# A change to a kernel

A Trainium2 kernel in raw Bass. Each change is traced through the code before it is run; then its result is given, and at the end why.

## The inputs

From the reference program:

~~~python
kernel_name = 'mk_adj_preln_d4_adj_r2_2c6823'
~~~

The reference program's inputs, by name, type and shape:

~~~text
x: float32 [4096, 256]
adj: float32 [4096, 4096]
L0_gnn_weightr: float32 [256, 256]
L0_gnn_weightd: float32 [256, 256]
L0_gnn_bias: float32 [256]
L1_gnn_W: float32 [256, 256]
L1_gnn_b: float32 [256]
L2_gnn_W: float32 [256, 256]
L2_gnn_b: float32 [256]
L3_gnn_W: float32 [256, 256]
L3_gnn_b: float32 [256]
~~~

## The kernel

This version passes the check below.

~~~python
import concourse.bass as bass
from concourse import mybir
from contextlib import ExitStack
P = 128
N = 4096
C = 256
T = N // P
KT = C // P
CHUNK = 512
CT = CHUNK // P
NCH = N // CHUNK
STREAMED = 3
STAGES = 3
BURST = 6
LENGTHS = (6, 8, 10, 12, 12, 12, 18, 22, 24, 30)
H_BOUND = C ** 0.5
G_SCALE = 2.0 ** 15 / H_BOUND
LN_EPS = 1e-5
LEAK = 0.01
F32 = mybir.dt.float32
F16 = mybir.dt.float16
F8 = mybir.dt.float8e4
I32 = mybir.dt.int32
ALU = mybir.AluOpType
ACT = mybir.ActivationFunctionType
AX = mybir.AxisListType
def plan_partials():
    halves = [(ch, 0) for ch in range(STREAMED, NCH)] + [(ch, 1) for ch in reversed(range(STREAMED, NCH))]
    units = [(ch, c, n) for (ch, c), n in zip(halves[-len(LENGTHS):], LENGTHS)]
    bursts, u, at = [], 0, 0
    for j in range(T):
        there = 2 * (j // 2) + 2
        steps = []
        while len(steps) < BURST and u < len(units) and at < min(units[u][2], there):
            steps.append((u, at))
            at += 1
        if u < len(units) and at == units[u][2]:
            u, at = u + 1, 0
        bursts.append(steps)
    assert u == len(units)
    return units, bursts
def build(nc, x_in, adj, wr, wd, b0, w1t, b1, w2t, b2, w3, b3, out):
    ctx = ExitStack()
    with ctx:
        def sb(name, shape, dt):
            return ctx.enter_context(nc.sbuf_tensor(name, shape, dt))
        def sem(name):
            return ctx.enter_context(nc.semaphore(name))
        x_dram = nc.dram_tensor("x_between_layers", (N, C), F32, kind="Internal").ap()
        g_dram = nc.dram_tensor("g_next", (NCH, P, CT * 2 * C), F16, kind="Internal").ap()
        units, bursts = plan_partials()
        first_left = {(ch, c): n for ch, c, n in units}
        partial_dram = nc.dram_tensor("partial_sums", (len(units), P, CHUNK), F32, kind="Internal").ap()
        a8 = sb("a8", [P, T, N], F8)
        g = sb("g", [P, T, 2, C], F16)
        arena = sb("arena", [P, 4 * (N // 2)], F32)
        stage = arena[:, 0:STAGES * (N // 2)].rearrange("p (s n) -> p s n", s=STAGES)
        def part(first, words):
            return arena[:, first:first + words]
        CW = CT * C
        pooledT = part(0, 2 * CW).rearrange("p (b k n) -> p b k n", b=2, k=KT)
        x = part(2 * CW, 2 * CW).rearrange("p (b t c) -> p b t c", b=2, t=CT)
        update = part(4 * CW, CW).rearrange("p (t c) -> p t c", t=CT)
        gfull = part(5 * CW, CW).rearrange("p (t c) -> p t c", t=CT)
        g_out = part(6 * CW, CW).bitcast(F16).rearrange("p (t s c) -> p t s c", t=CT, s=2)
        partial_out = part(6 * CW, CW).rearrange("p (b n) -> p b n", b=2)
        partial_in = part(7 * CW, CW).rearrange("p (k n) -> p k n", k=KT)
        diag = part(7 * CW, CW).bitcast(F16).rearrange("p (b t m n) -> p b t m n", b=2, t=CT, m=2)
        slots = sb("slots", [P, 6, KT, C], F32)
        y0 = slots[:, 0]
        x_pairs = slots[:, 1:3]
        w_in = slots[:, 3:5]
        hT = slots[:, 5].rearrange("p a c -> p (a c)").rearrange("p (k b n) -> p k b n", k=KT, b=2)
        w_proj = slots[:, 0:4]
        bias = slots[:, 4:6].rearrange("p s a c -> p (s a) c")
        ident = sb("ident", [P, P], F32)
        rowsum = sb("rowsum", [P, T, 2], F32)
        deg1 = sb("deg1", [P, T], F32)
        deg = sb("deg", [P, T], F32)
        deg_hi = sb("deg_hi", [P, T], F16)
        deg_hi32 = sb("deg_hi32", [P, T], F32)
        deg_lo32 = sb("deg_lo32", [P, T], F32)
        dinv1 = sb("dinv1", [P, T], F32)
        dinv = sb("dinv", [P, T], F32)
        out_scale = sb("out_scale", [P, 4, T], F32)
        g_scale = sb("g_scale", [P, 4, T], F32)
        wmax_part = sb("wmax_part", [P, 1], F32)
        wmax = sb("wmax", [P, 2], F32)
        stats = sb("stats", [P, CT, 6], F32)
        mv = sb("mv", [P, CT, 2], F32)
        radicand = sb("radicand", [P, CT], F32)
        root = sb("root", [P, CT], F32)
        y0_scale = sb("y0_scale", [P, 2], F32)
        ln_scale = sb("ln_scale", [P, CT], F32)
        newton_a = sb("newton_a", [P, T], F32)
        newton_b = sb("newton_b", [P, T], F32)
        bank = [ctx.enter_context(nc.psum_tensor(f"bank{k}", [P, CHUNK], F32)) for k in range(8)]
        def acc(ch):
            k = 2 * ((ch + 1) % 2)
            return bank[k], bank[k + 1]
        def acc_streamed(ch):
            return bank[2 * ch], bank[2 * ch + 1]
        def y_of(ch, q):
            return bank[4 + 2 * ((ch + 1) % 2) + q // 2][:, (q % 2) * C:(q % 2 + 1) * C]
        partial_bank, input_bank = bank[6], bank[7]
        w_in_loaded = sem("w_in_loaded")
        bias_in = sem("bias_in")
        proj_in = sem("proj_in")
        x_pair_in = [sem("x_pair_in0"), sem("x_pair_in1")]
        stage_in = [sem(f"stage_in{s}") for s in range(STAGES)]
        partial_copied = sem("partial_copied")
        partial_stored = [sem("partial_stored0"), sem("partial_stored1")]
        partial_loaded = sem("partial_loaded")
        partial_added = sem("partial_added")
        partial_summed = sem("partial_summed")
        x_in_sb = [sem("x_in_sb0"), sem("x_in_sb1")]
        x_stored = [sem("x_stored0"), sem("x_stored1")]
        g_spilled = sem("g_spilled")
        g_in = [sem(f"g_in{k}") for k in range(NCH)]
        ident_made = sem("ident_made")
        wmax_part_made = sem("wmax_part_made")
        wmax_made = sem("wmax_made")
        diag_added = sem("diag_added")
        a8_made = sem("a8_made")
        streamed = sem("streamed")
        h_made = sem("h_made")
        hT_done = sem("hT_done")
        hT_copied = sem("hT_copied")
        y0_done = sem("y0_done")
        g0_made = sem("g0_made")
        proj_ident_made = sem("proj_ident_made")
        acc_done = sem("acc_done")
        group_used = sem("group_used")
        diag_patched = sem("diag_patched")
        pooled_made = sem("pooled_made")
        y_done = sem("y_done")
        y_read = sem("y_read")
        tanh_in = sem("tanh_in")
        tanh_done = sem("tanh_done")
        gfull_made = sem("gfull_made")
        hi_made = sem("hi_made")
        g_made = sem("g_made")
        x_made = sem("x_made")
        diag_made = sem("diag_made")
        waits_past = sem("waits_past")
        dve_step = sem("dve_step")
        pool_step = sem("pool_step")
        block = ctx.enter_context(nc.Block())
        x_in_pairs = x_in.rearrange("(i b p) c -> i p b c", p=P, b=2)
        def chunks_of(a):
            return a.rearrange("(n t p) c -> n p t c", p=P, t=CT)
        def partials_up_to(ch):
            return sum(1 for uch, _, _ in units if uch <= ch)
        copied_behind = {j: [] for j in range(T)}
        for j, steps in enumerate(bursts):
            for u, at in steps:
                if at == units[u][2] - 1:
                    copied_behind[min(j + 3, T - 1)].append(u)
        def wait_past(eng, sem_, value):
            eng.wait_ge(sem_, value)
            if not isinstance(value, int):
                eng.sem_inc(waits_past, 1)
        @block.sync
        def _(sp):
            for k, w in enumerate((wr, wd)):
                sp.dma_start(w_in[:, k], w.rearrange("(k p) n -> p k n", p=P)).then_inc(w_in_loaded, 16)
            for i in range(2):
                sp.dma_start(x_pairs[:, i], x_in_pairs[i]).then_inc(x_pair_in[i], 16)
            def load_blocks(m, blocks, first):
                for k in range(2 * blocks):
                    if not (first and k < STAGES):
                        sp.wait_ge(a8_made, m * 6 + (k + 1 - STAGES))
                    sp.dma_start(stage[:, k % STAGES, :],
                                 adj[bass.ds((m * 3 + k // 2) * P, P), (k % 2) * (N // 2):(k % 2 + 1) * (N // 2)]) \
                        .then_inc(stage_in[k % STAGES], 16)
            load_blocks(0, 3, True)
            with nc.sync.Fori(1, T // 3) as m:
                load_blocks(m, 3, False)
            load_blocks(T // 3, T % 3, False)
            sp.wait_ge(a8_made, 2 * T)
            for b in range(2):
                sp.dma_start(x[:, b], chunks_of(x_in)[b]).then_inc(x_in_sb[b], 16)
            sp.wait_ge(y0_done, T // 2)
            for l, b in enumerate((b0, b1, b2, b3)):
                sp.dma_start(bias[:, l, :], b.rearrange("(a c) -> a c", a=1).to_broadcast([P, C])) \
                    .then_inc(bias_in, 16)
            for k, w in enumerate((w1t, w2t, w3)):
                sp.dma_start(w_proj[:, k + 1], w.rearrange("(k p) n -> p k n", p=P)).then_inc(proj_in, 16)
            def after_chunk(layer, ch, b, src, src_ch):
                n = ch + layer * NCH
                sp.wait_ge(x_made, n + 1)
                sp.dma_start(chunks_of(x_dram if layer < 3 else out)[ch], x[:, b]).then_inc(x_stored[b], 16)
                if layer < 3:
                    sp.wait_ge(g_made, n + 1)
                    sp.dma_start(g_dram[ch], g_out.rearrange("p t s c -> p (t s c)")).then_inc(g_spilled, 16)
                if src is not None:
                    sp.wait_ge(x_stored[b], (ch - b) * 8 + (16 + layer * (NCH // 2) * 16))
                    sp.dma_start(x[:, b], chunks_of(src)[src_ch]).then_inc(x_in_sb[b], 16)
            for ch in range(NCH):
                after_chunk(0, ch, ch % 2, x_in if ch < NCH - 2 else x_dram, (ch + 2) % NCH)
            for layer in range(1, 4):
                src = x_dram
                with nc.sync.Fori(0, NCH // 2 - 1) as pair:
                    for b in range(2):
                        after_chunk(layer, pair * 2 + b, b, src, pair * 2 + (b + 2))
                for b in range(2):
                    after_chunk(layer, NCH - 2 + b, b, x_dram if layer < 3 else None, b)
            for b in range(2):
                sp.wait_ge(x_stored[b], 16 * 4 * (NCH // 2))
        @block.gpsimd
        def _(pool):
            pool.memset(ident[:, :], 0.0).then_inc(pool_step, 1)
            pool.wait_ge(pool_step, 1)
            pool.affine_select(out=ident[:, :], in_=ident[:, :], compare_op=ALU.not_equal, fill=1.0,
                               base=0, pattern=[[-1, P]], channel_multiplier=1).then_inc(ident_made, 1)
            pool.wait_ge(wmax_part_made, 1)
            pool.partition_all_reduce(wmax[:, 0:1], wmax_part[:, 0:1], P,
                                      bass.bass_isa.ReduceOp.max).then_inc(wmax_made, 1)
            pool.wait_ge(ident_made, 1)
            for j in range(T):
                pool.wait_ge(a8_made, 2 * j + 2)
                at = a8[:, j, j * P:(j + 1) * P]
                pool.tensor_tensor(at, at, ident[:, :], ALU.add, saturate=False).then_inc(diag_added, 1)
                for u in copied_behind[j]:
                    pool.wait_ge(partial_copied, u + 1)
                    pool.dma_start(partial_dram[u], partial_out[:, u % 2, :]).then_inc(partial_stored[u % 2], 16)
            def load_partials(ch):
                for u, (uch, c, _) in enumerate(units):
                    if uch == ch:
                        pool.wait_ge(partial_stored[u % 2], 16 * (u // 2 + 1))
                        pool.dma_start(partial_in[:, c, :], partial_dram[u]).then_inc(partial_loaded, 16)
            def add_partials(ch):
                pool.wait_ge(partial_loaded, 16 * partials_up_to(ch))
                pool.wait_ge(pooled_made, 2 * (ch + 1))
                for c in range(KT):
                    if (ch, c) in first_left:
                        at = pooledT[:, ch % 2, c, :]
                        pool.tensor_tensor(at, at, partial_in[:, c, :], ALU.add).then_inc(partial_added, 1)
                if ch + 1 < NCH:
                    pool.wait_ge(partial_added, partials_up_to(ch))
                    load_partials(ch + 1)
            def patch_diagonal(layer, ch):
                if layer == 0 and ch < STREAMED:
                    pool.wait_ge(streamed, T)
                else:
                    pool.wait_ge(acc_done, layer * NCH + ch + 1 - STREAMED)
                for j in range(ch * CT, (ch + 1) * CT):
                    at = a8[:, j, j * P:(j + 1) * P]
                    last = pool.tensor_tensor(at, at, ident[:, :], ALU.subtract if layer == 0 else ALU.add,
                                              saturate=False)
                last.then_inc(diag_patched, 1)
            def bring_back(layer, k):
                group = g[:, k * CT:(k + 1) * CT].rearrange("p t s c -> p (t s c)")
                if k < NCH - 1:
                    pool.wait_ge(group_used, layer * (NCH - 1) + k + 1)
                    pool.wait_ge(g_spilled, 16 * (layer * NCH + k + 1))
                    pool.dma_start(group, g_dram[k]).then_inc(g_in[k], 16)
                else:
                    pool.wait_ge(acc_done, (layer + 1) * NCH - STREAMED)
                    pool.wait_ge(g_made, (layer + 1) * NCH)
                    pool.dma_start(group, g_out.rearrange("p t s c -> p (t s c)")).then_inc(g_in[k], 16)
            load_partials(STREAMED)
            for layer in range(3):
                for ch in range(NCH - 1):
                    if layer == 0 and ch >= STREAMED:
                        add_partials(ch)
                    if layer < 2:
                        patch_diagonal(layer, ch)
                for k in range(NCH - 1):
                    if layer == 0 and k == NCH - 2:
                        add_partials(NCH - 1)
                    bring_back(layer, k)
                if layer < 2:
                    patch_diagonal(layer, NCH - 1)
                bring_back(layer, NCH - 1)
        @block.tensor
        def _(pe):
            def transpose_h(i):
                pe.wait_ge(h_made, i + 1)
                for k in range(KT):
                    for b in range(2):
                        last = nc.tensor.transpose(input_bank[:, (k * 2 + b) * P:(k * 2 + b + 1) * P],
                                                   x_pairs[:, i % 2, b, k * P:(k + 1) * P], ident[:, :])
                last.then_inc(hT_done, 1)
            def input_product(i):
                pe.wait_ge(hT_copied, i + 1)
                for b in range(2):
                    for k in range(KT):
                        last = nc.tensor.matmul(input_bank[:, b * C:(b + 1) * C], hT[:, k, b, :],
                                                w_in[:, i // (T // 4), k, :],
                                                start=(k == 0), stop=(k == KT - 1))
                last.then_inc(y0_done, 1)
            def pool_half(bank_, ch, c, j, first, last):
                for s in range(2):
                    done = nc.tensor.matmul(bank_[:, :], g[:, j, s, c * P:(c + 1) * P],
                                            a8[:, j, ch * CHUNK:(ch + 1) * CHUNK],
                                            start=(first and s == 0), stop=(last and s == 1))
                return done
            def pool_block(banks, ch, j, last_block=True):
                for c in range(KT):
                    done = pool_half(banks[c], ch, c, j, j == 0, last_block and j == T - 1)
                return done
            def partial_burst(steps):
                for u, j in steps:
                    ch, c, n = units[u]
                    if j == 0 and u > 0:
                        pe.wait_ge(partial_copied, u)
                    done = pool_half(partial_bank, ch, c, j, j == 0, j == n - 1)
                    if j == n - 1:
                        done.then_inc(partial_summed, 1)
            pe.wait_ge(ident_made, 1)
            pe.wait_ge(w_in_loaded, 16 * 2)
            transpose_h(0)
            input_product(0)
            for i in range(T // 2):
                pe.wait_ge(g0_made, i + 1)
                if i + 1 < T // 2:
                    transpose_h(i + 1)
                for b in range(2):
                    j = 2 * i + b
                    pe.wait_ge(diag_added, j + 1)
                    for ch in range(STREAMED):
                        last = pool_block(acc_streamed(ch), ch, j)
                    last.then_inc(streamed, 1)
                    partial_burst(bursts[j])
                    if b == 0 and i + 1 < T // 2:
                        input_product(i + 1)
            def early(ch):
                return min(first_left.get((ch, c), 0) for c in range(KT)) + 10
            def pool_chunk(layer, ch, n, before, diagonal):
                if n is not None:
                    wait_past(pe, pooled_made, n * 2 - 2)
                if layer is not None and not diagonal:
                    wait_past(pe, diag_patched, (layer - 1) * NCH + (ch + 1))
                last_of_layer = ch == NCH - 1
                done, groups = None, 0
                for j in range(T):
                    if layer is not None and j % CT == 0:
                        wait_past(pe, g_in[j // CT], layer * 16)
                    if layer is None:
                        for c in range(KT):
                            first = first_left.get((ch, c), 0)
                            if j >= first:
                                done = pool_half(acc(ch)[c], ch, c, j, j == first, j == T - 1)
                    else:
                        done = pool_block(acc(ch), ch, j, last_block=not diagonal)
                    passed = (j + 1) // CT
                    if last_of_layer and done is not None and groups < passed < NCH and not diagonal:
                        done.then_inc(group_used, passed - groups)
                        groups = passed
                    for at, step in before:
                        if j == at:
                            step()
                if diagonal:
                    for q in range(CT):
                        for c in range(KT):
                            for s in range(2):
                                for m in range(2):
                                    done = nc.tensor.matmul(
                                        acc(ch)[c][:, q * P:(q + 1) * P],
                                        g[:, ch * CT + q, s, c * P:(c + 1) * P], diag[:, ch % 2, q, m, :],
                                        start=False, stop=(q == CT - 1 and s == 1 and m == 1))
                done.then_inc(acc_done, 1)
            def project(ch, n, weights):
                pe.wait_ge(pooled_made, n * 2 + 2)
                if ch < 0:
                    pe.wait_ge(partial_added, len(units))
                pe.wait_ge(y_read, n - 1)
                for q in range(CT):
                    for k in range(KT):
                        done = nc.tensor.matmul(y_of(ch, q), pooledT[:, ch % 2, k, q * P:(q + 1) * P],
                                                weights[:, k, :], start=(k == 0), stop=(k == KT - 1))
                done.then_inc(y_done, 1)
            def untranspose(ch):
                pe.wait_ge(pooled_made, ch * 2 + 2)
                if ch >= STREAMED:
                    pe.wait_ge(partial_added, partials_up_to(ch))
                if ch == 0:
                    pe.wait_ge(partial_copied, len(units))
                if ch == 1:
                    pe.wait_ge(pooled_made, 2 * STREAMED)
                if ch >= 2:
                    pe.wait_ge(y_read, ch - 1)
                for q in range(CT):
                    for k in range(KT):
                        done = nc.tensor.transpose(y_of(ch, q)[:, k * P:(k + 1) * P],
                                                   pooledT[:, ch % 2, k, q * P:(q + 1) * P], ident[:, :])
                done.then_inc(y_done, 1)
            for ch in range(STREAMED, NCH):
                if ch == STREAMED:
                    pe.wait_ge(pooled_made, 2)
                    before = [(2, lambda: untranspose(0)), (8, lambda: untranspose(1)),
                              (16, lambda: untranspose(2))]
                    pool_chunk(None, ch, None, before, False)
                else:
                    pool_chunk(None, ch, ch, [(early(ch), lambda: untranspose(ch - 1))], False)
            def pool_layer(layer, diagonal):
                for ch in range(NCH):
                    n = layer * NCH + ch
                    w = w_proj[:, layer - 1] if ch == 0 else w_proj[:, layer]
                    before = [(3, lambda: project(ch - 1, n - 1, w))]
                    if diagonal:
                        before.append((T - 1, lambda: pe.wait_ge(diag_made, ch + 1)))
                    pool_chunk(layer, ch, n, before, diagonal)
            pe.wait_ge(proj_in, 16 * 3)
            pe.wait_ge(proj_ident_made, 1)
            with nc.tensor.Fori(1, 3) as layer:
                pool_layer(layer, False)
            pool_layer(3, True)
            project(NCH - 1, 4 * NCH - 1, w_proj[:, 3])
        @block.scalar
        def _(act):
            def convert(j):
                for h in range(2):
                    k = 2 * j + h
                    act.wait_ge(stage_in[k % STAGES], 16 * (k // STAGES + 1))
                    nc.scalar.activation(a8[:, j, h * (N // 2):(h + 1) * (N // 2)], stage[:, k % STAGES, :],
                                         ACT.Copy, accum_out=rowsum[:, j, h:h + 1], saturate=False) \
                        .then_inc(a8_made, 1)
            def copy_hT(i):
                act.wait_ge(hT_done, i + 1)
                if i > 0:
                    act.wait_ge(y0_done, i)
                nc.scalar.activation(hT.rearrange("p k b n -> p (k b n)"), input_bank[:, :], ACT.Relu) \
                    .then_inc(hT_copied, 1)
                if i + 2 < T // 2:
                    act.dma_start(x_pairs[:, i % 2], x_in_pairs[i + 2]).then_inc(x_pair_in[i % 2], 16)
            copy_hT(0)
            for j in range(T):
                convert(j)
                for u in copied_behind[j]:
                    act.wait_ge(partial_summed, u + 1)
                    if u >= 2:
                        act.wait_ge(partial_stored[u % 2], 16 * (u // 2))
                    nc.scalar.copy(partial_out[:, u % 2, :], partial_bank[:, :]).then_inc(partial_copied, 1)
                if j % 2 == 0 and j > 0:
                    copy_hT(j // 2)
            act.wait_ge(streamed, T)
            for ch in range(STREAMED):
                if ch == 2:
                    act.wait_ge(y_done, 1)
                for c in range(KT):
                    nc.scalar.copy(pooledT[:, ch % 2, c, :], acc_streamed(ch)[c][:, :]).then_inc(pooled_made, 1)
            def copy_pooled(parity, n):
                act.wait_ge(acc_done, n - (STREAMED - 1))
                act.wait_ge(y_done, n - 1)
                for c in range(KT):
                    nc.scalar.copy(pooledT[:, parity, c, :], acc(parity)[c][:, :]).then_inc(pooled_made, 1)
            def g_hi(layer, n):
                if layer == 3:
                    return
                if layer == 2:
                    act.wait_ge(tanh_in, n - (2 * NCH - 1))
                    nc.scalar.activation(update[:, :, :], update[:, :, :], ACT.Tanh).then_inc(tanh_done, 1)
                act.wait_ge(gfull_made, n + 1)
                if layer > 0 or not isinstance(n, int) or n > 0:
                    act.wait_ge(g_spilled, n * 16)
                nc.scalar.activation(g_out[:, :, 0, :], gfull[:, :, :], ACT.Relu).then_inc(hi_made, 1)
            for b in range(2):
                act.wait_ge(partial_stored[b], 16 * ((len(units) + 1 - b) // 2))
            copied_after = {0: 3, 1: 4, 2: 5, 4: 6, 5: 7}
            for ch in range(NCH):
                g_hi(0, ch)
                if ch in copied_after:
                    copy_pooled(copied_after[ch] % 2, copied_after[ch])
            for layer in range(1, 4):
                if layer < 3:
                    act.wait_ge(g_in[NCH - 1], 16 * layer)
                with nc.scalar.Fori(0, NCH // 2) as pair:
                    for b in range(2):
                        n = pair * 2 + (layer * NCH + b)
                        copy_pooled(b, n)
                        g_hi(layer, n)
        @block.vector
        def _(dve):
            class Steps:
                def __init__(self):
                    self.base, self.taken = 0, 0
                def after(self, ins, before_norm=False):
                    ins.then_inc(dve_step, 1)
                    self.taken += 1
                    if before_norm:
                        wait_past(dve, dve_step, self.base + self.taken)
                    else:
                        dve.wait_ge(dve_step, self.base + self.taken)
                def loop(self, start, stop, body, per_pass):
                    total = self.base + self.taken
                    with nc.vector.Fori(start, stop) as i:
                        self.base = (i - start) * per_pass + total
                        self.taken = 0
                        body(i)
                        assert self.taken == per_pass, (self.taken, per_pass)
                    self.base = 0
                    self.taken = total + per_pass * (stop - start)
            st = Steps()
            after = st.after
            V = nc.vector
            def rsqrt(dst, src, a, b):
                after(V.tensor_scalar(a.bitcast(I32), src.bitcast(I32), 1, None, ALU.logical_shift_right))
                after(V.tensor_scalar(dst.bitcast(I32), a.bitcast(I32), -1.0, float(0x5f3759df),
                                      ALU.mult, ALU.add))
                for _ in range(3):
                    after(V.tensor_tensor(a, dst, dst, ALU.mult))
                    after(V.scalar_tensor_tensor(b, a, -0.5, src, ALU.mult, ALU.mult))
                    after(V.scalar_tensor_tensor(dst, b, 1.5, dst, ALU.add, ALU.mult))
            RSQRT_STEPS = 11
            def norm_stats(tiles, n, var_out):
                for q in range(n):
                    last = V.bn_stats(stats[:, q, :], tiles[:, q, :])
                after(last, before_norm=True)
                for q in range(n):
                    last = V.bn_aggr(mv[:, q, :], stats[:, q, :])
                after(last)
                after(V.tensor_scalar(var_out, mv[:, 0:n, 1], LN_EPS, None, ALU.add))
            dve.wait_ge(w_in_loaded, 16 * 2)
            V.tensor_reduce(wmax_part[:, 0:1], w_in.rearrange("p a k n -> p (a k n)"), AX.X, ALU.max,
                            apply_absolute_value=True).then_inc(wmax_part_made, 1)
            dve.wait_ge(wmax_made, 1)
            after(V.tensor_scalar(wmax[:, 0:1], wmax[:, 0:1], C * 2.0 ** -15, 1e-30, ALU.mult, ALU.max))
            after(V.reciprocal(wmax[:, 1:2], wmax[:, 0:1]))
            def pair_step(i, parity, norm, weigh):
                if norm:
                    tiles = x_pairs[:, parity]
                    wait_past(dve, x_pair_in[parity], (i - parity) * 8 + 16)
                    norm_stats(tiles, 2, radicand[:, 2:4])
                if weigh:
                    cols = bass.ds((i - 1) * 2, 2)
                    dve.wait_ge(a8_made, i * 4)
                    after(V.scalar_tensor_tensor(radicand[:, 0:2], rowsum[:, cols, 0], 1.0, rowsum[:, cols, 1],
                                                 ALU.add, ALU.add))
                    V.tensor_copy(deg1[:, cols], radicand[:, 0:2])
                used = slice(0 if weigh else 2, 4 if norm else 2)
                rsqrt(root[:, used], radicand[:, used], newton_a[:, used], newton_b[:, used])
                if norm:
                    for b in range(2):
                        last = V.tensor_scalar(tiles[:, b, :], tiles[:, b, :], mv[:, b, 0:1],
                                               root[:, 2 + b:3 + b], ALU.subtract, ALU.mult)
                    last.then_inc(h_made, 1)
                if weigh:
                    V.tensor_copy(dinv1[:, cols], root[:, 0:2])
                    after(V.tensor_scalar(y0_scale[:, :], root[:, 0:2], wmax[:, 1:2], None, ALU.mult))
                    dve.wait_ge(y0_done, i)
                    for b in range(2):
                        last = V.tensor_scalar(y0[:, b, :], input_bank[:, b * C:(b + 1) * C],
                                               y0_scale[:, b:b + 1], None, ALU.mult)
                    after(last)
                    pair = g[:, cols]
                    after(V.tensor_copy(pair[:, :, 0, :], y0[:, :, :]))
                    V.tensor_tensor(pair[:, :, 1, :], y0[:, :, :], pair[:, :, 0, :], ALU.subtract) \
                        .then_inc(g0_made, 1)
                    dve.wait_ge(g0_made, i)
            pair_step(0, 0, True, False)
            dve.wait_ge(h_made, 1)
            pair_step(1, 1, True, True)
            st.loop(1, T // 4, lambda m: [pair_step(m * 2 + b, b, True, True) for b in range(2)],
                    2 * (3 + 1 + RSQRT_STEPS + 3))
            pair_step(T // 2, 0, False, True)
            after(V.tensor_scalar(deg[:, :], deg1[:, :], -1.0, 1.0, ALU.add, ALU.max))
            V.tensor_scalar(out_scale[:, 0, :], dinv1[:, :], wmax[:, 0:1], None, ALU.mult)
            rsqrt(dinv[:, :], deg[:, :], newton_a[:, :], newton_b[:, :])
            V.tensor_scalar(out_scale[:, 1, :], dinv[:, :], 1.0 / G_SCALE, None, ALU.mult)
            V.tensor_scalar(out_scale[:, 2, :], dinv1[:, :], 1.0 / G_SCALE, None, ALU.mult)
            after(V.reciprocal(newton_a[:, :], deg[:, :]))
            V.tensor_scalar(out_scale[:, 3, :], newton_a[:, :], 1.0 / G_SCALE, None, ALU.mult)
            V.tensor_scalar(g_scale[:, 1, :], dinv[:, :], G_SCALE, None, ALU.mult)
            V.tensor_scalar(g_scale[:, 2, :], dinv1[:, :], G_SCALE, None, ALU.mult)
            V.memset(g_scale[:, 3, :], G_SCALE)
            after(V.tensor_copy(deg_hi[:, :], deg[:, :]))
            after(V.tensor_copy(deg_hi32[:, :], deg_hi[:, :]))
            after(V.tensor_tensor(deg_lo32[:, :], deg[:, :], deg_hi32[:, :], ALU.subtract))
            after(V.memset(w_proj[:, 0, :, :], 0.0))
            for k in range(KT):
                last = V.tensor_copy(w_proj[:, 0, k, k * P:(k + 1) * P], ident[:, :])
            last.then_inc(proj_ident_made, 1)
            dve.wait_ge(bias_in, 16 * 4)
            def make_diag(ch, parity):
                for q in range(CT):
                    t = ch * CT + q
                    V.tensor_scalar(diag[:, parity, q, 0, :], ident[:, :], deg_hi32[:, bass.ds(t, 1)], None, ALU.mult)
                    last = V.tensor_scalar(diag[:, parity, q, 1, :], ident[:, :], deg_lo32[:, bass.ds(t, 1)],
                                           None, ALU.mult)
                last.then_inc(diag_made, 1)
            def finish(layer, ch, parity):
                n = ch + layer * NCH
                t = ch * CT
                xs = x[:, parity]
                dve.wait_ge(y_done, n + 1)
                for q in range(CT):
                    last = V.scalar_tensor_tensor(update[:, q, :], y_of(parity, q), out_scale[:, layer, bass.ds(t + q, 1)],
                                                  bias[:, layer, :], ALU.mult, ALU.add)
                last.then_inc(y_read, 1)
                dve.wait_ge(y_read, n + 1)
                if layer == 0:
                    after(V.scalar_tensor_tensor(update[:, :, :], update[:, :, :], LEAK, update[:, :, :], ALU.mult, ALU.max))
                elif layer == 2:
                    V.tensor_copy(stats[:, 0, 0:1], update[:, CT - 1, 0:1]).then_inc(tanh_in, 1)
                    dve.wait_ge(tanh_done, ch + 1)
                dve.wait_ge(x_in_sb[parity], (n - parity) * 8 + 16)
                if layer == 3:
                    V.scalar_tensor_tensor(xs, update[:, :, :], 0.0, xs, ALU.max, ALU.add).then_inc(x_made, 1)
                    dve.wait_ge(x_made, n + 1)
                    return
                V.tensor_tensor(xs, update[:, :, :], xs, ALU.add).then_inc(x_made, 1)
                wait_past(dve, x_made, n + 1)
                norm_stats(xs, CT, radicand[:, 0:CT])
                rsqrt(root[:, 0:CT], radicand[:, 0:CT], newton_a[:, 0:CT], newton_b[:, 0:CT])
                after(V.tensor_tensor(ln_scale[:, :], root[:, 0:CT], g_scale[:, layer + 1, bass.ds(t, CT)], ALU.mult))
                for q in range(CT):
                    last = V.tensor_scalar(gfull[:, q, :], xs[:, q, :], mv[:, q, 0:1],
                                           ln_scale[:, q:q + 1], ALU.subtract, ALU.mult)
                last.then_inc(gfull_made, 1)
                dve.wait_ge(gfull_made, n + 1)
                dve.wait_ge(hi_made, n + 1)
                V.scalar_tensor_tensor(g_out[:, :, 1, :], gfull[:, :, :], 0.0, g_out[:, :, 0, :],
                                       ALU.max, ALU.subtract).then_inc(g_made, 1)
                dve.wait_ge(g_made, n + 1)
            for ch in range(NCH):
                finish(0, ch, ch % 2)
            norm_steps = 3 + RSQRT_STEPS + 1
            finish_steps = [None, norm_steps, norm_steps, 0]
            for layer in range(1, 4):
                def pair_of_chunks(pair):
                    for b in range(2):
                        ch = pair * 2 + b
                        if layer == 3:
                            dve.wait_ge(acc_done, ch + (3 * NCH + 1 - STREAMED))
                        finish(layer, ch, b)
                        if layer == 3:
                            make_diag_ahead(ch, b)
                def make_diag_ahead(ch, b):
                    make_diag(ch + 2, b)
                if layer < 3:
                    st.loop(0, NCH // 2, pair_of_chunks, 2 * finish_steps[layer])
                else:
                    for b in range(2):
                        make_diag(b, b)
                    st.loop(0, NCH // 2 - 1, pair_of_chunks, 0)
                    for b in range(2):
                        finish(3, NCH - 2 + b, b)
_INS = ["x", "adj", "L0_gnn_weightr", "L0_gnn_weightd", "L0_gnn_bias", "L1_gnn_W", "L1_gnn_b",
        "L2_gnn_W", "L2_gnn_b", "L3_gnn_W", "L3_gnn_b"]
def kernel(**inputs):
    import numpy as _np
    import concourse.bacc as _bacc
    from concourse import mybir as _mybir
    from concourse.bass_utils import run_bass_kernel_spmd as _run
    nc = _bacc.Bacc("TRN2", target_bir_lowering=False, num_devices=1)
    arrays, args = {}, []
    for name in _INS:
        a = _np.asarray(inputs[name])
        if name in ("L1_gnn_W", "L2_gnn_W"):
            a = a.T
        a = _np.ascontiguousarray(a)
        arrays[f"in_{name}"] = a
        args.append(nc.dram_tensor(f"in_{name}", a.shape, _mybir.dt.from_np(a.dtype), kind="ExternalInput").ap())
    out = nc.dram_tensor("out", (4096, 256), _mybir.dt.float32, kind="ExternalOutput").ap()
    build(nc, *args, out)
    r = _run(nc, [arrays], core_ids=[0])
    return r.results[0]["out"]
~~~

## The check

Each version is built for the chip and then run in the instruction-level simulator with its race detector on. The run must end, and the outputs must be finite and agree with the reference within bounds. A version can fail by a data race, a semaphore race, a deadlock, NaN or inf, wrong values, a read of memory that it has not written, or a refusal by the build. The simulator fills memory that was never written with NaN and refuses most reads of bytes that still belong to an earlier tile.

## Change 1, to the kernel above

~~~diff
--- before.py
+++ after.py
@@ -65,7 +65,8 @@
         g_out = part(6 * CW, CW).bitcast(F16).rearrange("p (t s c) -> p t s c", t=CT, s=2)
         partial_out = part(6 * CW, CW).rearrange("p (b n) -> p b n", b=2)
         partial_in = part(7 * CW, CW).rearrange("p (k n) -> p k n", k=KT)
-        diag = part(7 * CW, CW).bitcast(F16).rearrange("p (b t m n) -> p b t m n", b=2, t=CT, m=2)
+        diag = part(7 * CW, CW // 2).bitcast(F16).rearrange("p (b t n) -> p b t n", b=2, t=CT)
+        odd_diag = part(7 * CW + CW // 2, CT * P).rearrange("p (t n) -> p t n", t=CT)
         slots = sb("slots", [P, 6, KT, C], F32)
         y0 = slots[:, 0]
         x_pairs = slots[:, 1:3]
@@ -77,9 +78,9 @@
         rowsum = sb("rowsum", [P, T, 2], F32)
         deg1 = sb("deg1", [P, T], F32)
         deg = sb("deg", [P, T], F32)
-        deg_hi = sb("deg_hi", [P, T], F16)
-        deg_hi32 = sb("deg_hi32", [P, T], F32)
-        deg_lo32 = sb("deg_lo32", [P, T], F32)
+        deg_bits = sb("deg_bits", [P, T], I32)
+        deg_odd = sb("deg_odd", [P, T], F32)
+        deg_even = sb("deg_even", [P, T], F32)
         dinv1 = sb("dinv1", [P, T], F32)
         dinv = sb("dinv", [P, T], F32)
         out_scale = sb("out_scale", [P, 4, T], F32)
@@ -133,6 +134,9 @@
         group_used = sem("group_used")
         diag_patched = sem("diag_patched")
         pooled_made = sem("pooled_made")
+        last_pooled = [sem("last_pooled0"), sem("last_pooled1")]
+        last_y_done = sem("last_y_done")
+        last_x_made = sem("last_x_made")
         y_done = sem("y_done")
         y_read = sem("y_read")
         tanh_in = sem("tanh_in")
@@ -141,6 +145,8 @@
         hi_made = sem("hi_made")
         g_made = sem("g_made")
         x_made = sem("x_made")
+        odd_made = sem("odd_made")
+        odd_diag_made = sem("odd_diag_made")
         diag_made = sem("diag_made")
         waits_past = sem("waits_past")
         dve_step = sem("dve_step")
@@ -156,6 +162,8 @@
             for u, at in steps:
                 if at == units[u][2] - 1:
                     copied_behind[min(j + 3, T - 1)].append(u)
+        def last_half(c, q):
+            return pooledT[:, (NCH - 1) % 2, c, q * P:(q + 1) * P]
         def wait_past(eng, sem_, value):
             eng.wait_ge(sem_, value)
             if not isinstance(value, int):
@@ -203,10 +211,13 @@
                 with nc.sync.Fori(0, NCH // 2 - 1) as pair:
                     for b in range(2):
                         after_chunk(layer, pair * 2 + b, b, src, pair * 2 + (b + 2))
-                for b in range(2):
+                for b in range(2 if layer < 3 else 1):
                     after_chunk(layer, NCH - 2 + b, b, x_dram if layer < 3 else None, b)
-            for b in range(2):
-                sp.wait_ge(x_stored[b], 16 * 4 * (NCH // 2))
+            for q in range(CT):
+                sp.wait_ge(last_x_made, q + 1)
+                sp.dma_start(chunks_of(out)[NCH - 1, :, q, :], x[:, 1, q, :]).then_inc(x_stored[1], 16)
+            sp.wait_ge(x_stored[0], 16 * 4 * (NCH // 2))
+            sp.wait_ge(x_stored[1], 16 * (4 * (NCH // 2) + CT - 1))
         @block.gpsimd
         def _(pool):
             pool.memset(ident[:, :], 0.0).then_inc(pool_step, 1)
@@ -244,10 +255,19 @@
                     pool.wait_ge(streamed, T)
                 else:
                     pool.wait_ge(acc_done, layer * NCH + ch + 1 - STREAMED)
-                for j in range(ch * CT, (ch + 1) * CT):
-                    at = a8[:, j, j * P:(j + 1) * P]
-                    last = pool.tensor_tensor(at, at, ident[:, :], ALU.subtract if layer == 0 else ALU.add,
-                                              saturate=False)
+                if layer == 2:
+                    pool.tensor_tensor(odd_diag[:, :, :], ident.rearrange("p (a n) -> p a n", a=1).to_broadcast([P, CT, P]),
+                                       deg_odd[:, ch * CT:(ch + 1) * CT].rearrange("p (t a) -> p t a", a=1)
+                                       .to_broadcast([P, CT, P]), ALU.mult).then_inc(odd_diag_made, 1)
+                    pool.wait_ge(odd_diag_made, ch + 1)
+                for q in range(CT):
+                    at = a8[:, ch * CT + q, (ch * CT + q) * P:(ch * CT + q + 1) * P]
+                    last = pool.tensor_tensor(at, at, odd_diag[:, q, :] if layer == 2 else ident[:, :],
+                                              ALU.subtract if layer == 0 else ALU.add, saturate=False)
+                    if layer == 2 and q == CT - 1:
+                        last.then_inc(diag_patched, 1)
+                        pool.wait_ge(diag_patched, 2 * NCH + ch + 1)
+                        return
                 last.then_inc(diag_patched, 1)
             def bring_back(layer, k):
                 group = g[:, k * CT:(k + 1) * CT].rearrange("p t s c -> p (t s c)")
@@ -260,18 +280,17 @@
                     pool.wait_ge(g_made, (layer + 1) * NCH)
                     pool.dma_start(group, g_out.rearrange("p t s c -> p (t s c)")).then_inc(g_in[k], 16)
             load_partials(STREAMED)
+            pool.wait_ge(odd_made, 1)
             for layer in range(3):
                 for ch in range(NCH - 1):
                     if layer == 0 and ch >= STREAMED:
                         add_partials(ch)
-                    if layer < 2:
-                        patch_diagonal(layer, ch)
+                    patch_diagonal(layer, ch)
                 for k in range(NCH - 1):
                     if layer == 0 and k == NCH - 2:
                         add_partials(NCH - 1)
                     bring_back(layer, k)
-                if layer < 2:
-                    patch_diagonal(layer, NCH - 1)
+                patch_diagonal(layer, NCH - 1)
                 bring_back(layer, NCH - 1)
         @block.tensor
         def _(pe):
@@ -330,7 +349,7 @@
             def pool_chunk(layer, ch, n, before, diagonal):
                 if n is not None:
                     wait_past(pe, pooled_made, n * 2 - 2)
-                if layer is not None and not diagonal:
+                if layer is not None:
                     wait_past(pe, diag_patched, (layer - 1) * NCH + (ch + 1))
                 last_of_layer = ch == NCH - 1
                 done, groups = None, 0
@@ -355,11 +374,10 @@
                     for q in range(CT):
                         for c in range(KT):
                             for s in range(2):
-                                for m in range(2):
-                                    done = nc.tensor.matmul(
-                                        acc(ch)[c][:, q * P:(q + 1) * P],
-                                        g[:, ch * CT + q, s, c * P:(c + 1) * P], diag[:, ch % 2, q, m, :],
-                                        start=False, stop=(q == CT - 1 and s == 1 and m == 1))
+                                done = nc.tensor.matmul(
+                                    acc(ch)[c][:, q * P:(q + 1) * P],
+                                    g[:, ch * CT + q, s, c * P:(c + 1) * P], diag[:, ch % 2, q, :],
+                                    start=False, stop=(q == CT - 1 and s == 1))
                 done.then_inc(acc_done, 1)
             def project(ch, n, weights):
                 pe.wait_ge(pooled_made, n * 2 + 2)
@@ -398,7 +416,7 @@
                 for ch in range(NCH):
                     n = layer * NCH + ch
                     w = w_proj[:, layer - 1] if ch == 0 else w_proj[:, layer]
-                    before = [(3, lambda: project(ch - 1, n - 1, w))]
+                    before = [(3 if ch > 0 else 11, lambda: project(ch - 1, n - 1, w))]
                     if diagonal:
                         before.append((T - 1, lambda: pe.wait_ge(diag_made, ch + 1)))
                     pool_chunk(layer, ch, n, before, diagonal)
@@ -407,7 +425,12 @@
             with nc.tensor.Fori(1, 3) as layer:
                 pool_layer(layer, False)
             pool_layer(3, True)
-            project(NCH - 1, 4 * NCH - 1, w_proj[:, 3])
+            for q in range(CT):
+                for k in range(KT):
+                    pe.wait_ge(last_pooled[k], q + 1)
+                    done = nc.tensor.matmul(y_of(NCH - 1, q), pooledT[:, (NCH - 1) % 2, k, q * P:(q + 1) * P],
+                                            w_proj[:, 3, k, :], start=(k == 0), stop=(k == KT - 1))
+                done.then_inc(last_y_done, 1)
         @block.scalar
         def _(act):
             def convert(j):
@@ -466,11 +489,16 @@
             for layer in range(1, 4):
                 if layer < 3:
                     act.wait_ge(g_in[NCH - 1], 16 * layer)
-                with nc.scalar.Fori(0, NCH // 2) as pair:
+                with nc.scalar.Fori(0, NCH // 2 - (1 if layer == 3 else 0)) as pair:
                     for b in range(2):
                         n = pair * 2 + (layer * NCH + b)
                         copy_pooled(b, n)
                         g_hi(layer, n)
+            copy_pooled(0, 4 * NCH - 2)
+            act.wait_ge(acc_done, 4 * NCH - STREAMED)
+            act.wait_ge(y_done, 4 * NCH - 2)
+            for q in range(CT):
+                nc.scalar.copy(last_half(0, q), acc(NCH - 1)[0][:, q * P:(q + 1) * P]).then_inc(last_pooled[0], 1)
         @block.vector
         def _(dve):
             class Steps:
@@ -565,9 +593,11 @@
             V.tensor_scalar(g_scale[:, 1, :], dinv[:, :], G_SCALE, None, ALU.mult)
             V.tensor_scalar(g_scale[:, 2, :], dinv1[:, :], G_SCALE, None, ALU.mult)
             V.memset(g_scale[:, 3, :], G_SCALE)
-            after(V.tensor_copy(deg_hi[:, :], deg[:, :]))
-            after(V.tensor_copy(deg_hi32[:, :], deg_hi[:, :]))
-            after(V.tensor_tensor(deg_lo32[:, :], deg[:, :], deg_hi32[:, :], ALU.subtract))
+            after(V.tensor_copy(deg_bits[:, :], deg[:, :]))
+            after(V.tensor_scalar(deg_bits[:, :], deg_bits[:, :], 1, None, ALU.bitwise_and))
+            V.tensor_copy(deg_odd[:, :], deg_bits[:, :]).then_inc(odd_made, 1)
+            dve.wait_ge(odd_made, 1)
+            after(V.tensor_tensor(deg_even[:, :], deg[:, :], deg_odd[:, :], ALU.subtract))
             after(V.memset(w_proj[:, 0, :, :], 0.0))
             for k in range(KT):
                 last = V.tensor_copy(w_proj[:, 0, k, k * P:(k + 1) * P], ident[:, :])
@@ -575,23 +605,24 @@
             dve.wait_ge(bias_in, 16 * 4)
             def make_diag(ch, parity):
                 for q in range(CT):
-                    t = ch * CT + q
-                    V.tensor_scalar(diag[:, parity, q, 0, :], ident[:, :], deg_hi32[:, bass.ds(t, 1)], None, ALU.mult)
-                    last = V.tensor_scalar(diag[:, parity, q, 1, :], ident[:, :], deg_lo32[:, bass.ds(t, 1)],
-                                           None, ALU.mult)
+                    last = V.tensor_scalar(diag[:, parity, q, :], ident[:, :],
+                                           deg_even[:, bass.ds(ch * CT + q, 1)], None, ALU.mult)
                 last.then_inc(diag_made, 1)
-            def finish(layer, ch, parity):
+            def scale_y(layer, ch, parity):
                 n = ch + layer * NCH
-                t = ch * CT
-                xs = x[:, parity]
                 dve.wait_ge(y_done, n + 1)
                 for q in range(CT):
-                    last = V.scalar_tensor_tensor(update[:, q, :], y_of(parity, q), out_scale[:, layer, bass.ds(t + q, 1)],
+                    last = V.scalar_tensor_tensor(update[:, q, :], y_of(parity, q),
+                                                  out_scale[:, layer, bass.ds(ch * CT + q, 1)],
                                                   bias[:, layer, :], ALU.mult, ALU.add)
                 last.then_inc(y_read, 1)
                 dve.wait_ge(y_read, n + 1)
+            def new_x(layer, ch, parity):
+                n = ch + layer * NCH
+                xs = x[:, parity]
                 if layer == 0:
-                    after(V.scalar_tensor_tensor(update[:, :, :], update[:, :, :], LEAK, update[:, :, :], ALU.mult, ALU.max))
+                    after(V.scalar_tensor_tensor(update[:, :, :], update[:, :, :], LEAK, update[:, :, :],
+                                                 ALU.mult, ALU.max))
                 elif layer == 2:
                     V.tensor_copy(stats[:, 0, 0:1], update[:, CT - 1, 0:1]).then_inc(tanh_in, 1)
                     dve.wait_ge(tanh_done, ch + 1)
@@ -604,18 +635,30 @@
                 wait_past(dve, x_made, n + 1)
                 norm_stats(xs, CT, radicand[:, 0:CT])
                 rsqrt(root[:, 0:CT], radicand[:, 0:CT], newton_a[:, 0:CT], newton_b[:, 0:CT])
-                after(V.tensor_tensor(ln_scale[:, :], root[:, 0:CT], g_scale[:, layer + 1, bass.ds(t, CT)], ALU.mult))
+                after(V.tensor_tensor(ln_scale[:, :], root[:, 0:CT], g_scale[:, layer + 1, bass.ds(ch * CT, CT)],
+                                      ALU.mult))
                 for q in range(CT):
                     last = V.tensor_scalar(gfull[:, q, :], xs[:, q, :], mv[:, q, 0:1],
                                            ln_scale[:, q:q + 1], ALU.subtract, ALU.mult)
                 last.then_inc(gfull_made, 1)
+            def g_lo(layer, ch):
+                n = ch + layer * NCH
                 dve.wait_ge(gfull_made, n + 1)
                 dve.wait_ge(hi_made, n + 1)
                 V.scalar_tensor_tensor(g_out[:, :, 1, :], gfull[:, :, :], 0.0, g_out[:, :, 0, :],
                                        ALU.max, ALU.subtract).then_inc(g_made, 1)
                 dve.wait_ge(g_made, n + 1)
+            def finish(layer, ch, parity):
+                scale_y(layer, ch, parity)
+                new_x(layer, ch, parity)
+                if layer < 3:
+                    g_lo(layer, ch)
+            scale_y(0, 0, 0)
             for ch in range(NCH):
-                finish(0, ch, ch % 2)
+                new_x(0, ch, ch % 2)
+                if ch + 1 < NCH:
+                    scale_y(0, ch + 1, (ch + 1) % 2)
+                g_lo(0, ch)
             norm_steps = 3 + RSQRT_STEPS + 1
             finish_steps = [None, norm_steps, norm_steps, 0]
             for layer in range(1, 4):
@@ -635,8 +678,18 @@
                     for b in range(2):
                         make_diag(b, b)
                     st.loop(0, NCH // 2 - 1, pair_of_chunks, 0)
-                    for b in range(2):
-                        finish(3, NCH - 2 + b, b)
+                    finish(3, NCH - 2, 0)
+            dve.wait_ge(acc_done, 4 * NCH - STREAMED)
+            dve.wait_ge(y_done, 4 * NCH - 2)
+            for q in range(CT):
+                V.tensor_copy(last_half(1, q), acc(NCH - 1)[1][:, q * P:(q + 1) * P]).then_inc(last_pooled[1], 1)
+            dve.wait_ge(x_in_sb[1], 16 * 4 * (NCH // 2))
+            for q in range(CT):
+                dve.wait_ge(last_y_done, q + 1)
+                after(V.scalar_tensor_tensor(update[:, q, :], y_of(NCH - 1, q), out_scale[:, 3, T - CT + q:T - CT + q + 1],
+                                             bias[:, 3, :], ALU.mult, ALU.add))
+                V.scalar_tensor_tensor(x[:, 1, q, :], update[:, q, :], 0.0, x[:, 1, q, :], ALU.max, ALU.add) \
+                    .then_inc(last_x_made, 1)
 _INS = ["x", "adj", "L0_gnn_weightr", "L0_gnn_weightd", "L0_gnn_bias", "L1_gnn_W", "L1_gnn_b",
         "L2_gnn_W", "L2_gnn_b", "L3_gnn_W", "L3_gnn_b"]
 def kernel(**inputs):
~~~

### Trace

1. Hunks in order.
- `diag` halves to one F16 plane; `odd_diag` takes the last 512 words at 7*CW.
- `deg_hi`/`deg_lo` become `deg_bits`, `deg_odd`, `deg_even`.
- New semaphores: `last_pooled`, `last_y_done`, `last_x_made`, `odd_made`, `odd_diag_made`.
- SP: the last layer-3 chunk is stored in four pieces.
- Pool: layer 2 now patches a8's diagonal with `odd_diag`.
- PE: a `diag_patched` wait for layer 3, one diag matmul per q/c/s, `project` at j = 11 for chunk 0, and a tail pipelined by q.
- ACT: the last two layer-3 chunks leave the loop.
- DVE: `finish` splits; layer 0 runs `scale_y(ch + 1)` before `g_lo(ch)`; a new tail.

2. Shapes. CW = 4*256 = 1024 words. `diag` has 512 words, or 1024 F16 = 2*4*128. `odd_diag` starts at 7*CW+512 and has 4*128 words. They are disjoint and end at 8*CW, the arena's size. Both overlay `partial_in`, last read by `add_partials(7)` in layer 0. PE waits for `partial_added` at `len(units)` before the projection of that chunk, and layer 2's acc_done lies later, so both first writes are ordered.

3. Degree split. `deg_bits` is a converted integer, then `bitwise_and` 1, then back to float. Each dependent pair has an `after` wait, and `odd_made` is waited before the subtraction. Even counts up to 4096 fit F16 exactly, and the diagonal gains at most 1, so fp8 holds small integers. The patch adds odd and the matmul adds even: the sum equals the old hi + lo for a 0/1 adjacency.

4. Does Pool's `pool.wait_ge(odd_made, 1)` deadlock? It stands after Pool's T loop, so every `diag_added` has been issued. DVE needs only y0_done and a8_made before it, plus earlier Pool work. It closes.

5. Layer 2 patch. At ch = 0 Pool waits acc_done 2*8+0+1-3 = 14; layer 0 gives 5 and layer 1 gives 8, so 14 is layer 2's first chunk. At ch = 7 the wait is 21. The build of `odd_diag` is awaited at ch + 1, and the patches at 16+ch+1 before the next build. PE's layer-3 wait, 2*8+ch+1, matches. All operands are SBUF, legal for Pool.

6. Does layer 0's reordered DVE deadlock? For ch = 0, `scale_y(1)` needs y_done 2, from untranspose(1) after pooled_made 6, which ACT's first loop supplies without g_hi. For ch = 5, `scale_y(6)` needs untranspose(6), pooled_made 14, and copy_pooled(6) follows g_hi(0,4), which needs gfull_made 5 and g_spilled 64; g_lo(3) is already issued. For ch = 6, `scale_y(7)` needs y_done 8, the project at j = 11 of layer 1. PE needs there g_in[0..2], pooled_made 16 (after g_hi(0,5)), y_read 6 and all partials. Pool reaches add_partials(7) after bring_back(0,5), wanting six spills; g_lo(5) precedes new_x(6). No cycle.

7. `update` is overwritten by the next `scale_y` only after `wait_past(dve, x_made, n + 1)`. `gfull` is rewritten after `g_lo` and hi_made. Later layers at j = 11 need g groups 0 to 2 only, from chunks long projected. It closes.

8. Tail counts. ACT's loop covers n = 24..29, then n = 30; pooled_made reaches 62, and PE's chunk 31 wants 60. x_in_sb[1]: 1+4+4+4+3 = 16 loads, matching 256. x_stored[1]: 15+4 = 19 = 16+CT-1. x_stored[0]: 16. All agree.

9. The removed `project(7, 31)` carried `pe.wait_ge(y_read, 30)`. Can the k = 0 matmul overwrite banks 4 and 5 before chunk 29 is read? PE waited `diag_made` 8 at j = 31; DVE increments it in make_diag(7), after finish(3, 5), which awaited y_read 30. Ordered.

10. `last_half` overwrites pooledT parity 1; both engines wait y_done 30, the end of chunk 29's projection. ACT reads acc(7)[0], bank 0, and DVE reads acc(7)[1], bank 1; acc_done 29 says both are complete. No shared bank here.

11. Tail projection: `y_of(NCH - 1, q)` has (7+1)%2 = 0, so its bank is 4 + q//2: q = 0 and 1 sit in bank 4, q = 2 and 3 in bank 5. PE posts `last_y_done` after each q. DVE reads bank 4 columns 0..255 on `dve.wait_ge(last_y_done, q + 1)` with q = 0. Is PE's q = 1 write to bank 4, columns 256..511, held until that read ends? PE waits only `last_pooled[0]` and `last_pooled[1]` at 2. DVE issues all four of its copies before the first read, and ACT's four depend on nothing from DVE's tail. So q = 1 matmuls start straight after q = 0, as DVE starts reading. Nothing orders the pair, on all four quadrants.

12. The Trainium skill's PSUM page says a TensorE write and a VectorE read in one bank × quadrant collide even at disjoint columns, without arbitration. The old code posted y_done once, after all four q. Bank 5 repeats the overlap at q = 2 and 3.

13. Weighing: deadlock, counts, values and the odd/even split close. The fault left is the tail's shared bank, with the timing close to guaranteed overlap. Forecast: a PSUM bank conflict between PE and DVE on bank 4; the remaining doubt is whether the detector judges by bank or by bytes, since the bytes are disjoint.

Verdict before the run: it fails with a data race (chance of passing: 35 in 100).

### Result

The version failed with a data race.

~~~text
PsumBankConflict: PSUM bank conflict (core 0): DVE READ(bank4) and the earlier PE WRITE(bank4) both use PSUM bank 4, partitions 0-31, and nothing orders them: the earlier instruction is PE instruction #4604 and engine DVE is only synchronized with PE instructions through #4602.
Prior Instruction I-4797 :  PE Matmult wait:S[last_pooled1]>=2 out=[dt.float32@bank4_set+256:[[512, 128], [1, 256]]] in=[dt.float32@slots_set+1792:[[3072, 128], [1, 256]], dt.float32@arena_set+1664:[[8192, 128], [1, 128]]] start_tensor_calc=False stop_tensor_calc=True tile_size=(128, 128) tile_position=(0, 0)  update:S[last_y_done]++1
Current Instruction I-6772 : DVE TensorScalarPtr wait:S[last_y_done]>=1 out=[dt.float32@arena_set+4096:[[8192, 128], [1, 256]]] in=[dt.float32@bank4_set:[[512, 128], [1, 256]], dt.float32@out_scale_set+124:[[128, 128], [1, 1]], dt.float32@slots_set+2816:[[3072, 128], [1, 256]]] op0=AluOpType.mult reverse0=False op1=AluOpType.add reverse1=False apply_transpose=False is_tensor_scalar_addr=False is_scalar_tensor_tensor=True is_tensor_tensor_scan=False negate_second_output=False  update:S[dve_step]++1
~~~

## Trying a fix

Step 11 found it: I-4797 is PE's q = 1, k = 1 matmul into bank 4 at column 256, and I-6772 is DVE's q = 0 read there, released by `last_y_done` at 1. Each q needs its own bank; banks 2 and 3 are free, preserving the pipeline.

~~~diff
--- before.py
+++ after.py
@@ -429,5 +429,5 @@
                 for k in range(KT):
                     pe.wait_ge(last_pooled[k], q + 1)
-                    done = nc.tensor.matmul(y_of(NCH - 1, q), pooledT[:, (NCH - 1) % 2, k, q * P:(q + 1) * P],
+                    done = nc.tensor.matmul(bank[2 + q][:, 0:C], pooledT[:, (NCH - 1) % 2, k, q * P:(q + 1) * P],
                                             w_proj[:, 3, k, :], start=(k == 0), stop=(k == KT - 1))
                 done.then_inc(last_y_done, 1)
@@ -687,5 +687,5 @@
             for q in range(CT):
                 dve.wait_ge(last_y_done, q + 1)
-                after(V.scalar_tensor_tensor(update[:, q, :], y_of(NCH - 1, q), out_scale[:, 3, T - CT + q:T - CT + q + 1],
+                after(V.scalar_tensor_tensor(update[:, q, :], bank[2 + q][:, 0:C], out_scale[:, 3, T - CT + q:T - CT + q + 1],
                                              bias[:, 3, :], ALU.mult, ALU.add))
                 V.scalar_tensor_tensor(x[:, 1, q, :], update[:, q, :], 0.0, x[:, 1, q, :], ALU.max, ALU.add) \
~~~

The four products use banks 2 to 5, so no later q writes the bank DVE reads. Banks 2 and 3 held chunk 30's sums; PE's wait for `pooled_made` 62 in `project(6, 30)` orders ACT's reads first. Banks 4 and 5 are ordered by `diag_made` 8, and `acc(NCH - 1)` stays in banks 0 and 1. No count changes. The remaining risk is a hidden fault in the last stores or the values. Chance of passing: 88 in 100.

The patched version passed the check.

The run confirms that one bank per `q` removes the conflict, and that the rest of the tail and the values hold; the patched version was not run on a chip. It cures the fault: PE's later products go to other banks, so the projection still overlaps DVE's reads. No wait is added and nothing of the change is given up. The two edited lines take effect together, and they also cover `q` = 2 and 3.

## Why change 1 failed

The Trainium skill's PSUM page decides it: conflicts go by bank and 32-partition quadrant, disjoint columns included. It measured a TensorE write against a VectorE read as `PSUM_COLLISION`, so a chip would raise that error when the two overlap; this kernel was not run on one. Before the change, the projection incremented `y_done` once, after all four `q`, so no read started before the last write.

The trace in hindsight. The forecast was right. Steps 11 and 12 decided it.

Step 4 is false in "DVE needs only y0_done and a8_made before it, plus earlier Pool work": before `odd_made` DVE also waits for `w_in_loaded` and `x_pair_in`. Both are supplied by DMAs that do not wait for Pool's `odd_made`, so its conclusion stands. The counts for the tail recompute, among them `acc_done` 29, 19 units of 16 on `x_stored[1]` and `y_read` 30.

The doubt in step 13, bank or bytes, is settled: the checker objects to disjoint columns. The overlap on bank 5, named in step 12, is absent from the patched version, where `q` 0 to 3 use banks 2 to 5.

To carry over. When one completion increment after a group of matmuls is split into one per piece, check that no later piece can be written, unordered with the read, into the bank and 32-partition quadrant from which another engine reads an earlier piece, even at disjoint columns. When pieces move to other banks, check the wait for those banks' previous readers.
